# Masked linear attention with FiLM, then a gated Mamba scan

A Trainium2 kernel in raw Bass, and a series of changes to it. Each change is traced through the code, then its result is given.

The kernel runs 64 tiles of 128 tokens through a masked linear-attention block with a FiLM projection, as a five-stage software pipeline in which every engine walks an `iteration(j, u, stages)` of its own in the same order. The residual `x1` and its normalised copy `xh` live in two slots each, and SP stores them to the DRAM tensors `resid` and `normed`. After `attention_over`, a Mamba scan runs over 16 chunks of 4 steps: SP gathers rows of `normed`, the tensor, scalar, vector and GpSimd engines share the work, and `rows` fills the two slots of `yo`, which SP stores to `ssm_out`. Order between engines, and between most dependent instructions of one engine, comes from counting semaphores, with `later` waiting for a tile's own count and `reuse` for the tile that last used a slot. The store semaphores begin with 16 added by the vector engine, and their waits are 16 higher to match.

## The inputs

The reference program's inputs, by name, type and shape:

~~~text
x: float32 [128, 64, 256]
cond_2048: float32 [128, 512]
itok_S_0_1023: int32 [64]
mask_BxS_ik0: int32 [128, 64]
L0_cond_norm_scale: float32 [256]
L0_cond_norm_bias: float32 [256]
L0_cond_Wq: float32 [256, 256]
L0_cond_bq: float32 [256]
L0_cond_Wk: float32 [256, 256]
L0_cond_bk: float32 [256]
L0_cond_Wv: float32 [256, 256]
L0_cond_bv: float32 [256]
L0_cond_film_emb_W: float32 [512, 512]
L0_cond_film_emb_b: float32 [512]
L0_cond_film_norm_scale: float32 [256]
L0_cond_film_norm_bias: float32 [256]
L0_cond_film_out_W: float32 [256, 256]
L0_cond_film_out_b: float32 [256]
L1_cond_W_ada: float32 [512, 768]
L1_cond_b_ada: float32 [768]
L1_cond_gamma: float32 [256]
L1_cond_beta: float32 [256]
L1_cond_W_in: float32 [256, 1024]
L1_cond_conv_w: float32 [512, 1, 4]
L1_cond_conv_b: float32 [512]
L1_cond_W_xp: float32 [512, 96]
L1_cond_W_dt: float32 [64, 512]
L1_cond_b_dt: float32 [512]
L1_cond_A_log: float32 [512, 16]
L1_cond_D_param: float32 [512]
L1_cond_W_out: float32 [512, 256]
~~~

## The kernel

This version passes the check below. Parts that the changes do not touch are left out, as marked.

~~~python
from contextlib import ExitStack
import concourse.bass as bass
from concourse import mybir
ALU = mybir.AluOpType
ACT = mybir.ActivationFunctionType
AX = mybir.AxisListType
F32 = mybir.dt.float32
I32 = mybir.dt.int32
P = 128
BATCH, STEPS, D = 128, 64, 256
COND = 512
HEADS = 16
DH = D // HEADS
FB = D // P
TILES = BATCH * STEPS // P
SEQS = P // STEPS
DI, DS, DTR, TAPS = 512, 16, 64, 4
CB = DI // P
KC = COND // P
T = 4
CHUNKS = STEPS // T
TOK = T * P
ITEMS = DS * T
PAIR = 2 * T
DECAY_BANKS = 3
EPS = 1e-5
XRING = 4
def build(nc, x, cond, itok, mask, norm_scale, norm_bias, Wq, bq, Wk, bk, Wv, bv,
# ... lines 29 to 32 left out
    resid = nc.dram_tensor("resid", (BATCH * STEPS, D), F32, kind="Internal").ap()
    normed = nc.dram_tensor("normed", (BATCH * STEPS, D), F32, kind="Internal").ap()
    ssm_out = nc.dram_tensor("ssm_out", (BATCH, STEPS, D), F32, kind="Internal").ap()
    resid_seq = resid.rearrange("(b t) f -> b t f", t=STEPS)
    normed_seq = normed.rearrange("(b t) f -> b t f", t=STEPS)
    with ExitStack() as ctx:
        def sem(name):
            return ctx.enter_context(nc.semaphore(name))
        def sb(name, shape, stack=ctx, dt=F32):
            return stack.enter_context(nc.sbuf_tensor(name, shape, dt))
# ... lines 43 to 131 left out
        bank = [ctx.enter_context(nc.psum_tensor(f"bank{i}", [P, 512], F32)) for i in range(8)]
        b_xT, b_qvp, b_kT, b_kq, b_at, b_y, b_ynT, b_fo_ps = bank
        y_bank = bank[0:4]
        dec_bank = bank[4:7]
# ... lines 136 to 141 left out
        s_ssm_w = sem("mamba_weights_loaded")
        s_pool = sem("pool_constants")
        s_const = sem("constants_done")
        s_ve = sem("vector_setup")
        s_ae = sem("scalar_setup")
        s_pe = sem("tensor_setup")
        s_step = sem("vector_setup_steps")
        s_apart = sem("waits_apart")
        names = ("x_stats x_meanvar x_rstd x_norm xT_ready xnT_ready qv_ready kT_ready mneg_ready "
                 "k_biased k_max k_shifted k_exp k_sum k_rec k_normed q_max q_shifted q_exp q_sum q_rec v_ready "
                 "kq_turned kq_ready at_half at_ready at_masked y_ready y_scaled y_stats y_meanvar y_rstd y_norm ynT_ready "
                 "film_in film_tanh film_act proj_ready x1_ready x1_stats x1_meanvar x1_rstd xh_ready "
                 "x_plus y_plus x1_plus").split()
        S = {n: sem(n) for n in names}
        s_x1_out = [sem(f"x1_stored{i}") for i in range(2)]
        s_xh_out = [sem(f"xh_stored{i}") for i in range(2)]
        block = ctx.enter_context(nc.Block())
        def apart(eng):
            eng.sem_inc(s_apart, 1)
        def later(eng, s, tile, need=1):
            eng.wait_ge(s, tile + need)
        def reuse(eng, s, tile, slots):
            if not isinstance(tile, int) or tile >= slots:
                eng.wait_ge(s, tile + (1 - slots))
        def attention_iterations(eng, iteration):
            for j in range(4):
                iteration(j, j, [s for s in range(5) if j - s >= 0])
            with eng.Fori(4, TILES - 3, 4) as j0:
                for u in range(4):
                    iteration(j0 + u, u, [0, 1, 2, 3, 4])
            for j in range(TILES, TILES + 4):
                iteration(j, j % 4, [s for s in range(5) if j - s < TILES])
        s_xg = sem("rows_gathered")
        s_side_filled = sem("side_filled")
# ... lines 176 to 192 left out
        s_yo = sem("y_rows_ready")
        s_y_out = [sem(f"y_rows_stored{i}") for i in range(2)]
        s_prep = sem("mamba_constants")
        s_prep_a = sem("mamba_constants_scalar")
# ... lines 197 to 200 left out
        JOBS = ("turn0 turn1 out0 turn2 turn3 out1 z0 z1 z2 z3 "
                "h0 h1 u0 u1 u2 u3 dtr bc dt0 dt1 dt2 dt3 x0 x1 x2 x3").split()
        POSTS, ZS = 6, 4
        PE_SLOT = dict(zip(JOBS, (1, 2, 4, 5, 6, 8, 10, 11, 12, 13,
                                  15, 17, 19, 22, 25, 28, 36, 38, 40, 41, 42, 43, 55, 57, 59, 61)))
        def product(c, job):
            n = JOBS.index(job)
            if isinstance(c, int) and c == -1:
                return n - POSTS - ZS
            if isinstance(c, int) and c == CHUNKS:
                return len(JOBS) * (CHUNKS - 1) + (len(JOBS) - POSTS) + n
            return c * len(JOBS) + (len(JOBS) - POSTS - ZS - POSTS) + n
        def filled(eng, c, job):
            eng.wait_ge(s_side_filled, product(c, job) + 1)
        def moved(eng, c, job):
            eng.wait_ge(s_side_moved, product(c, job) + 1)
        def side_free(eng, c, job):
            n = product(c, job)
            if not isinstance(n, int) or n > 0:
                eng.wait_ge(s_side_moved, n)
        def reached(eng, s, value):
            if not isinstance(value, int) or value > 0:
                eng.wait_ge(s, value)
        def mamba_bodies(eng, body):
            body(-1, 1, False, False, True)
            body(0, 0, False, True, True)
            with eng.Fori(1, CHUNKS - 2, 2) as c0:
                for u in range(2):
                    body(c0 + u, (1 + u) % 2, True, True, True)
            body(CHUNKS - 1, 1, True, True, False)
            body(CHUNKS, 0, True, False, False)
        def item_of(i):
            pair, w = i // PAIR, i % PAIR
            return 2 * pair + w % 2, w // 2
        def attention_over(eng):
            for q in range(2):
                eng.wait_ge(s_x1_out[q], 16 * TILES // 2 + 16)
                eng.wait_ge(s_xh_out[q], 16 * TILES // 2 + 16)
        FIN = 8
        def mamba_sync(sp):
            attention_over(sp)
            sp.wait_ge(s_step, 5)
            def gather(c):
                for t in range(T):
                    row = sp.value_load(order[0:1, bass.ds(c * T + t, 1)], min_val=0, max_val=STEPS - 1)
                    sp.dma_start(xg[:, t:t + 1, :], normed_seq[:, bass.ds(row, 1), :]).then_inc(s_xg, 16)
            gather(0)
            def body(c, par, post, scan, pre):
                if post:
                    for q in range(2):
                        sp.wait_ge(s_yo, (c - 1) * 2 + q + 1)
                        apart(sp)
                        sp.dma_start(ssm_out[:, bass.ds((c - 1) * T + 2 * q, 2), :], yo[:, q, :, :])\
                            .then_inc(s_y_out[q], 16)
                if pre and not (isinstance(c, int) and c + 2 >= CHUNKS):
                    filled(sp, c, "h1")
                    apart(sp)
                    gather(c + 2)
            body(-1, 1, False, False, True)
            body(0, 0, False, True, True)
            with sp.Fori(1, CHUNKS - 4, 2) as c0:
                for u in range(2):
                    body(c0 + u, (1 + u) % 2, True, True, True)
            for c in range(CHUNKS - 3, CHUNKS + 1):
                body(c, c % 2, True, c < CHUNKS, c < CHUNKS - 1)
            for q in range(2):
                sp.wait_ge(s_y_out[q], 16 * CHUNKS + 16)
            def group(g, p):
                for t in range(FIN):
                    row = sp.value_load(order[0:1, bass.ds(g * FIN + t, 1)], min_val=0, max_val=STEPS - 1)
                    sp.dma_start(fin_y[:, p, t:t + 1, :], ssm_out[:, bass.ds(row, 1), :]).then_inc(s_fin_y[p], 16)
                sp.dma_start(fin_r[:, p, :, :], resid_seq[:, bass.ds(g * FIN, FIN), :]).then_inc(s_fin_r[p], 16)
            def store(g, p):
                sp.wait_ge(s_sum, g + 1)
                sp.dma_start(out[:, bass.ds(g * FIN, FIN), :], fin_r[:, p, :, :]).then_inc(s_out, 16)
            group(0, 0)
            for g in range(STEPS // FIN):
                if g + 1 < STEPS // FIN:
                    if g >= 1:
                        sp.wait_ge(s_out, 16 * g)
                    group(g + 1, (g + 1) % 2)
                store(g, g % 2)
            sp.wait_ge(s_out, 16 * (STEPS // FIN))
        def mamba_gpsimd(gp):
            attention_over(gp)
            gp.memset(raw[:, :, 0:(TAPS - 1) * P], 0.0).then_inc(s_carried, 1)
            def make_diag(c, par, n):
                reached(gp, s_read, c * ITEMS + (n // 2 - 2) * PAIR + PAIR - 1 + n % 2)
                if n == 0:
                    moved(gp, c - 1, "bc")
                gp.tensor_tensor(c_diag[:, n % 4, :, :], ident[:, None, :].to_broadcast([P, T, P]),
                                 bc[:, par, :, DS + n:DS + n + 1].to_broadcast([P, T, P]), ALU.mult)\
                    .then_inc(s_cdiag, 1)
            def body(c, par, post, scan, pre):
                for pair in range(DS // 2):
                    for k in range(2):
                        if pair < DS // 2 - 1 and scan:
                            make_diag(c, par, 2 * pair + 2 + k)
                    if pre and pair == 1:
                        gp.wait_ge(s_xg, (c + 2) * 16 * T)
                        gp.tensor_tensor(xg[:, :, :], xg[:, :, :], mod_scale[:, None, :].to_broadcast([P, T, D]),
                                         ALU.mult).then_inc(s_modulated, 1)
                        gp.wait_ge(s_modulated, (c + 1) * 2 + 1)
                        gp.tensor_tensor(xg[:, :, :], xg[:, :, :], mod_shift[:, None, :].to_broadcast([P, T, D]),
                                         ALU.add).then_inc(s_modulated, 1)
                        if not (isinstance(c, int) and c == -1):
                            gp.wait_ge(s_tap, (c + 1) * 3 * CB)
                            apart(gp)
                            gp.tensor_copy(raw[:, :, 0:(TAPS - 1) * P], raw[:, :, TOK:TOK + (TAPS - 1) * P])\
                                .then_inc(s_carried, 1)
                    if pre and pair == 6:
                        gp.wait_ge(s_dt, c + 2)
                        gp.wait_ge(s_xs, c + 2)
                        gp.tensor_tensor(tmp[:, :, :], dtT[:, 1 - par, :, :], xs[:, :, :], ALU.mult)\
                            .then_inc(s_dtxT, 1)
                    if pre and pair == DS // 2 - 1:
                        for k in range(2):
                            make_diag(c + 1, 1 - par, k)
# ... lines 319 to 390 left out
            def body(c, par, post, scan, pre):
                for i in range(ITEMS):
                    if i + 2 < ITEMS:
                        if scan:
                            turn_decay(c, i + 2)
                    elif pre:
                        turn_decay(c + 1, i + 2 - ITEMS)
                    if scan and i in (1, 3, 5, 7):
                        skip_term(c, i // 2)
                    for n, job in enumerate(JOBS):
                        if PE_SLOT[job] == i and (post if n < POSTS else scan if n < POSTS + ZS else pre):
                            fill(c, par, job)
                    if scan and i >= 2:
                        read_state(c, i - 2)
                if scan:
                    read_state(c, ITEMS - 2)
                    read_state(c, ITEMS - 1)
# ... lines 408 to 454 left out
            def body(c, par, post, scan, pre):
                for i in range(ITEMS):
                    n, m = 2 * (i // PAIR + 1) + (i % PAIR) // CB, i % CB
                    if n < DS:
                        if scan:
                            make_decay(c, par, n, m)
                    elif pre:
                        make_decay(c + 1, 1 - par, n - DS, m)
                    for k, job in enumerate(JOBS):
                        if PE_SLOT[job] + 1 == i and job[:3] != "out" and \
                                (post if k < POSTS else scan if k < POSTS + ZS else pre):
                            move(c, par, job)
                    if scan and i == 15:
                        moved(act, c, "z3")
                        act.activation(flat, zs[:, :, :].rearrange("p a b -> p (a b)"), ACT.Tanh, scale=0.5)\
                            .then_inc(s_ztanh, 1)
                    if pre and i == 33:
                        act.wait_ge(s_tap, (c + 2) * 3 * CB)
                        reached(act, s_zs, c + 1)
                        act.activation(flat, xs[:, :, :].rearrange("p a b -> p (a b)"), ACT.Tanh, scale=0.5)\
                            .then_inc(s_xtanh, 1)
                    if pre and i == 45:
                        v = dtT[:, 1 - par, :, :].rearrange("p a b -> p (a b)")
                        moved(act, c, "dt3")
                        act.wait_ge(s_xs, c + 2)
                        act.activation(flat, v, ACT.Abs).then_inc(s_softexp, 1)
                        act.wait_ge(s_softexp, (c + 1) * 3 + 1)
                        act.activation(flat, flat, ACT.Exp, scale=-1.0).then_inc(s_softexp, 1)
                        act.wait_ge(s_softexp, (c + 1) * 3 + 2)
                        act.activation(flat, flat, ACT.Ln, bias=1.0).then_inc(s_softexp, 1)
            mamba_bodies(act, body)
        def mamba_vector(ve):
            attention_over(ve)
            ve.wait_ge(s_ssm_w, 16 * 6)
            ve.tensor_scalar(w_xp[:, :, 0:DTR], w_xp[:, :, 0:DTR], 0.5, None, ALU.mult).then_inc(s_step, 1)
            ve.tensor_scalar(w_xp[:, :, DTR:DTR + DS], w_xp[:, :, DTR:DTR + DS], 0.25, None, ALU.mult)\
                .then_inc(s_step, 1)
            ve.tensor_scalar(w_xp[:, :, DTR + DS:], w_xp[:, :, DTR + DS:], 0.5, None, ALU.mult).then_inc(s_step, 1)
            for m in range(CB):
                ve.tensor_scalar(d_diag[:, m, :], ident[:, :], d_col[:, m:m + 1], 0.5, ALU.mult, ALU.mult)\
                    .then_inc(s_step, 1)
            ve.wait_ge(s_prep_a, 1)
            ve.tensor_scalar(decay_rate[:, :, :], decay_rate[:, :, :], -1.0, None, ALU.mult).then_inc(s_step, 1)
            ve.memset(state[:, :, :], 0.0).then_inc(s_step, 1)
            ve.wait_ge(s_step, 19 + 9)
            ve.sem_inc(s_prep, 1)
            def keep_state(c, i):
                n, t = item_of(i)
                h = state[:, n, :] if t == 0 else fresh[:, n % 2, (t - 1) % 2, :]
                ve.wait_ge(s_turned, c * ITEMS + i + 1)
                reached(ve, s_state, c * ITEMS + i - 1)
                ve.tensor_tensor(dec_bank[i % DECAY_BANKS][:, :], dec_bank[i % DECAY_BANKS][:, :], h, ALU.mult)\
                    .then_inc(s_kept, 1)
            def feed_state(c, par, i):
                n, t = item_of(i)
                h = state[:, n, :] if t == T - 1 else fresh[:, n % 2, t % 2, :]
                if i < PAIR and i % 2 == 0:
                    moved(ve, c - 1, f"x{t}")
                ve.wait_ge(s_kept, c * ITEMS + i + 1)
                reached(ve, s_read, c * ITEMS + i - (PAIR if t % 2 else 4) + 1)
                ve.scalar_tensor_tensor(h, dtx[:, par, t, :], bc[:, par, t, n:n + 1], dec_bank[i % DECAY_BANKS][:, :],
                                        ALU.mult, ALU.add).then_inc(s_state, 1)
            def rows(c, q):
                filled(ve, c, f"out{q}")
                ve.wait_ge(s_y_out[q], c * 16)
                ve.tensor_tensor(yo[:, q, :, :], side[:, :].rearrange("p (a b) -> p a b", b=D),
                                 mod_gate[:, None, :].to_broadcast([P, 2, D]), ALU.mult).then_inc(s_side_moved, 1)
                moved(ve, c, f"out{q}")
                ve.sem_inc(s_yo, 1)
            def body(c, par, post, scan, pre):
                if post:
                    ve.wait_ge(s_read, c * ITEMS)
                    ve.wait_ge(s_zs, c)
                    for t in range(T):
                        ve.tensor_tensor(zs[:, t, :], y_bank[t][:, :], zs[:, t, :], ALU.mult).then_inc(s_gated, 1)
                for i in range(0, ITEMS, 2):
                    if scan:
                        keep_state(c, i)
                        keep_state(c, i + 1)
                        feed_state(c, par, i)
                        feed_state(c, par, i + 1)
                    if post and i == 4:
                        rows(c, 0)
                    if post and i == 8:
                        rows(c, 1)
                    if scan and i == 18:
                        ve.wait_ge(s_ztanh, c + 1)
                        zf = zs[:, :, :].rearrange("p a b -> p (a b)")
                        ve.scalar_tensor_tensor(zf, tmp[:, :, :].rearrange("p a b -> p (a b)"), 1.0, zf,
                                                ALU.add, ALU.mult).then_inc(s_zs, 1)
                    if pre and i in (20, 24, 26, 30):
                        m = (20, 24, 26, 30).index(i)
                        ve.wait_ge(s_tap0, (c + 1) * CB + m + 1)
                        for k in range(TAPS - 1):
                            if k:
                                ve.wait_ge(s_tap, (c + 1) * 3 * CB + 3 * m + k)
                            ve.scalar_tensor_tensor(xs[:, m, :], raw[:, m, k * P:k * P + TOK], taps[:, m, k:k + 1],
                                                    xs[:, m, :], ALU.mult, ALU.add).then_inc(s_tap, 1)
                    if pre and i == 34:
                        ve.wait_ge(s_xtanh, c + 2)
                        xf = xs[:, :, :].rearrange("p a b -> p (a b)")
                        ve.scalar_tensor_tensor(xf, tmp[:, :, :].rearrange("p a b -> p (a b)"), 1.0, xf,
                                                ALU.add, ALU.mult).then_inc(s_xs, 1)
                    if pre and i == 50:
                        ve.wait_ge(s_softexp, (c + 2) * 3)
                        v = dtT[:, 1 - par, :, :].rearrange("p a b -> p (a b)")
                        ve.scalar_tensor_tensor(v, v, 0.0, tmp[:, :, :].rearrange("p a b -> p (a b)"),
                                                ALU.max, ALU.add).then_inc(s_dt, 1)
            mamba_bodies(ve, body)
            for g in range(STEPS // FIN):
# ... lines 565 to 569 left out
        def _(sp):
            with nc.allow_non_contiguous_dma(reason="short per-feature vectors"):
                for dst, src in ((ns_col, norm_scale), (nb_col, norm_bias), (bk_col, bk),
                                 (fns_col, film_norm_scale), (fnb_col, film_norm_bias), (fb_col, film_b),
                                 (conv_bias, conv_b), (dt_bias, b_dt), (d_col, D_param)):
                    sp.dma_start(dst, src.rearrange("(c p) -> p c", p=P)).then_inc(s_cols, 16)
            sp.dma_start(cond_s[:, :], cond).then_inc(s_cond, 16)
            sp.dma_start(film_w[:, :, :], film_W.rearrange("(c p) n -> p c n", p=P)).then_inc(s_cond, 16)
            sp.dma_start(ada_w[:, :, :], W_ada.rearrange("(c p) n -> p c n", p=P)).then_inc(s_cond, 16)
            sp.dma_start(b_mod[:, :], b_ada.rearrange("(a n) -> a n", a=1)).then_inc(s_cond, 16)
            sp.dma_start(gamma_bc[:, :], gamma.rearrange("(a n) -> a n", a=1).to_broadcast([P, D])).then_inc(s_cond, 16)
            sp.dma_start(beta_bc[:, :], beta.rearrange("(a n) -> a n", a=1).to_broadcast([P, D])).then_inc(s_cond, 16)
            sp.dma_start(mask_i[:, :], mask_flat.rearrange("(k p) -> k p", p=P)).then_inc(s_cond, 16)
            sp.dma_start(order_i[:, :], itok.rearrange("(a n) -> a n", a=1)).then_inc(s_cond, 16)
            for dst, src in ((w_qv[:, :, 0:D], Wq), (w_qv[:, :, D:2 * D], Wv), (w_k[:, :, :], Wk),
                             (w_fo[:, :, :], film_out_W)):
                sp.dma_start(dst, src.rearrange("(c p) n -> p c n", p=P)).then_inc(s_attn_w, 16)
            for dst, src in ((b_qv[:, 0:D], bq), (b_qv[:, D:2 * D], bv), (b_fo[:, :], film_out_b)):
                sp.dma_start(dst, src.rearrange("(a n) -> a n", a=1)).then_inc(s_attn_w, 16)
            def iteration(j, u, stages):
                if 0 in stages:
                    reuse(sp, S["x1_ready"], j, XRING)
                    apart(sp)
                    sp.dma_start(xt[:, u, :], x_tok[bass.ts(j, P), :]).then_inc(s_x[u], 16)
                    reuse(sp, S["mneg_ready"], j, 2)
                    apart(sp)
                    sp.dma_start(mask_bc[:, u % 2, :],
                                 mask_flat[bass.ts(j, P)].rearrange("(a n) -> a n", a=1).to_broadcast([P, P]))\
                        .then_inc(s_mk[u % 2], 16)
                if 4 in stages:
                    k, p = j - 4, u % 2
                    later(sp, S["x1_ready"], k)
                    apart(sp)
                    sp.dma_start(resid[bass.ts(k, P), :], x1[:, p, :]).then_inc(s_x1_out[p], 16)
                    later(sp, S["xh_ready"], k)
                    apart(sp)
                    sp.dma_start(normed[bass.ts(k, P), :], xh[:, p, :]).then_inc(s_xh_out[p], 16)
                if isinstance(j, int) and j == 3:
                    for dst, src in ((w_in[:, :, :], W_in), (w_xp[:, :, :], W_xp), (w_out[:, :, :], W_out)):
                        sp.dma_start(dst, src.rearrange("(c p) n -> p c n", p=P)).then_inc(s_ssm_w, 16)
                    sp.dma_start(w_dt[:, :], W_dt).then_inc(s_ssm_w, 16)
                    sp.dma_start(decay_rate[:, :, :], A_log.rearrange("(c p) n -> p c n", p=P)).then_inc(s_ssm_w, 16)
                    sp.dma_start(taps[:, :, :], conv_w.rearrange("(c p) o k -> p c (o k)", p=P)).then_inc(s_ssm_w, 16)
            attention_iterations(sp, iteration)
            mamba_sync(sp)
        @block.gpsimd
        def _(gp):
            gp.memset(ident[:, :], 0.0).then_inc(s_pool, 1)
            gp.memset(head_mask[:, :, :], 1.0).then_inc(s_pool, 1)
            gp.memset(half_pow[:, :], -0.5).then_inc(s_pool, 1)
            gp.memset(ones_row[:, :], 1.0).then_inc(s_pool, 1)
            gp.wait_ge(s_pool, 4)
            gp.affine_select(out=ident[:, :], in_=ident[:, :], compare_op=ALU.not_equal, fill=1.0, base=0,
                             pattern=[[-1, P]], channel_multiplier=1).then_inc(s_pool, 1)
            hm = head_mask[:, :, :].rearrange("p a (g c) -> p a g c", c=DH)
            gp.affine_select(out=hm, in_=hm, compare_op=ALU.is_ge, fill=0.0, base=0,
                             pattern=[[0, 4], [-DH, P // DH], [0, DH]], channel_multiplier=1).then_inc(s_pool, 1)
            gp.wait_ge(s_pool, 6)
            gp.affine_select(out=hm, in_=hm, compare_op=ALU.is_ge, fill=0.0, base=DH - 1,
                             pattern=[[0, 4], [DH, P // DH], [0, DH]], channel_multiplier=-1).then_inc(s_pool, 1)
            gp.wait_ge(s_pool, 7)
            def rsqrt(norm, slot, tile, meanvar, plus, done):
                later(gp, S[meanvar], tile)
                apart(gp)
                gp.tensor_scalar(rstd[:, norm, slot, 1:2], mv[:, norm, slot, 1:2], EPS, None, ALU.add)\
                    .then_inc(S[plus], 1)
                later(gp, S[plus], tile)
                gp.tensor_tensor(rstd[:, norm, slot, 0:1], rstd[:, norm, slot, 1:2], half_pow[:, :], ALU.pow)\
                    .then_inc(S[done], 1)
            def iteration(j, u, stages):
                if 0 in stages:
                    rsqrt(0, u % 2, j, "x_meanvar", "x_plus", "x_rstd")
                if 2 in stages:
                    rsqrt(1, u % 2, j - 2, "y_meanvar", "y_plus", "y_rstd")
                if 3 in stages:
                    rsqrt(2, (u + 1) % 2, j - 3, "x1_meanvar", "x1_plus", "x1_rstd")
            attention_iterations(gp, iteration)
            mamba_gpsimd(gp)
        @block.tensor
        def _(pe):
            pe.wait_ge(s_pool, 7)
            pe.wait_ge(s_ve, 1)
            for c in range(KC):
                mm = pe.transpose(bank[0][:, c * P:(c + 1) * P], cond_s[:, c * P:(c + 1) * P], ident[:, :])
            mm.then_inc(s_pe, 1)
            pe.wait_ge(s_ve, 2)
            pe.transpose(bank[1][:, 0:TILES], mask_f[:, :], ident[0:STEPS, 0:STEPS]).then_inc(s_pe, 1)
            pe.wait_ge(s_ae, 2)
            for m in range(4):
# ... lines 659 to 676 left out
            def iteration(j, u, stages):
# ... lines 678 to 693 left out
                if 2 in stages:
                    later(pe, S["at_half"], j - 2)
                    heads_product(p2, 1).then_inc(S["at_ready"], 1)
                if 1 in stages:
                    k = j - 1
                    reuse(pe, S["v_ready"], k, 1)
                    pe.matmul(b_qvp[:, :], ones_row[:, :], b_qv[:, :], start=True, stop=False)
                    for c in range(FB):
                        mm = pe.matmul(b_qvp[:, :], xnT[:, p1, c, :], w_qv[:, c, :], start=False, stop=(c == FB - 1))
                    mm.then_inc(S["qv_ready"], 1)
                if 2 in stages:
                    k = j - 2
                    later(pe, S["at_masked"], k)
                    reuse(pe, S["y_scaled"], k, 1)
                    for i in range(4):
                        q, h = i // FB, i % FB
                        mm = pe.matmul(b_y[q * STEPS:(q + 1) * STEPS, h * P:(h + 1) * P],
                                       kq[:, p2, D + h * P + q * STEPS:D + h * P + (q + 1) * STEPS],
                                       attnT[:, i, :], start=True, stop=True)
                    mm.then_inc(S["y_ready"], 1)
                if 0 in stages:
                    later(pe, S["x_norm"], j)
# ... lines 716 to 738 left out
                if 2 in stages:
                    k = j - 2
                    later(pe, S["y_norm"], k)
                    reuse(pe, S["film_in"], k, 1)
                    for c in range(FB):
                        mm = pe.transpose(b_ynT[:, c * P:(c + 1) * P], yn[:, c * P:(c + 1) * P], ident[:, :])
# ... lines 745 to 748 left out
        def _(act):
            act.wait_ge(s_cond, 16 * 8)
            act.activation(cond_t[:, :], cond_s[:, :], ACT.Tanh, scale=0.5).then_inc(s_ae, 1)
            act.wait_ge(s_pe, 1)
            act.activation(cond_T[:, :, :].rearrange("p a b -> p (a b)"), bank[0][:, :], ACT.Copy).then_inc(s_ae, 1)
            def iteration(j, u, stages):
                p0, p1 = u % 2, (u - 1) % 2
                if 3 in stages:
                    later(act, S["film_in"], j - 3)
                    reuse(act, S["film_act"], j - 3, 1)
                    act.activation(fth[:, :], fu[:, :], ACT.Tanh, scale=0.5).then_inc(S["film_tanh"], 1)
                if 1 in stages:
                    k = j - 1
                    later(act, S["k_shifted"], k)
                    kk = kT[:, p1, :, :].rearrange("p a b -> p (a b)")
                    act.activation(kk, kk, ACT.Exp).then_inc(S["k_exp"], 1)
                    later(act, S["q_shifted"], k)
                    act.activation(qe[:, p1, :], qe[:, p1, :], ACT.Exp).then_inc(S["q_exp"], 1)
                    reuse(act, S["at_ready"], k, 2)
                    act.activation(vt[:, p1, :], b_qvp[:, D:2 * D], ACT.Copy, scale=keep[:, bass.ds(k, 1)])\
                        .then_inc(S["v_ready"], 1)
                if 0 in stages:
                    later(act, S["xT_ready"], j)
                    reuse(act, S["qv_ready"], j, 2)
                    for c in range(FB):
                        ins = act.activation(xnT[:, p0, c, :], b_xT[:, c * P:(c + 1) * P], ACT.Identity,
                                             scale=ns_col[:, c:c + 1], bias=nb_col[:, c:c + 1])
                    ins.then_inc(S["xnT_ready"], 1)
                if 1 in stages:
                    k = j - 1
                    later(act, S["kq_turned"], k)
                    reuse(act, S["y_ready"], k, 2)
                    act.activation(kq[:, p1, :], b_kq[:, :], ACT.Copy).then_inc(S["kq_ready"], 1)
            act.wait_ge(s_const, 1)
            attention_iterations(act, iteration)
            mamba_scalar(act)
        @block.vector
        def _(ve):
            for q in range(2):
                for stored in (s_x1_out[q], s_xh_out[q], s_y_out[q]):
                    ve.sem_inc(stored, 16)
            ve.wait_ge(s_ae, 1)
            ve.scalar_tensor_tensor(cond_t[:, :], cond_t[:, :], 1.0, cond_s[:, :], ALU.add, ALU.mult)\
                .then_inc(s_step, 1)
            ve.wait_ge(s_step, 1)
            ve.tensor_scalar(cond_s[:, :], cond_t[:, :], 0.5, None, ALU.mult).then_inc(s_ve, 1)
            ve.tensor_scalar(mask_f[:, :], mask_i[:, :], 1.0, None, ALU.not_equal).then_inc(s_ve, 1)
            ve.tensor_copy(order_f[:, 0, :], order_i[:, :]).then_inc(s_step, 1)
            ve.wait_ge(s_step, 2)
            ve.tensor_scalar(order_f[:, 1, :], order_f[:, 0, :], 0.0, float(STEPS), ALU.is_lt, ALU.mult)\
                .then_inc(s_step, 1)
            ve.wait_ge(s_step, 3)
            ve.tensor_tensor(order_f[:, 0, :], order_f[:, 0, :], order_f[:, 1, :], ALU.add).then_inc(s_step, 1)
            ve.wait_ge(s_step, 4)
            ve.tensor_scalar(order[:, :], order_f[:, 0, :], 0.0, float(STEPS - 1), ALU.max, ALU.min)\
                .then_inc(s_step, 1)
            ve.wait_ge(s_pe, 2)
            ve.tensor_copy(keep[:, :], bank[1][:, 0:TILES]).then_inc(s_step, 1)
            ve.wait_ge(s_pe, 3)
            ve.wait_ge(s_cols, 16 * 9)
            for c in range(FB):
                ve.tensor_scalar(film_s[:, c, :], bank[2][:, c * P:(c + 1) * P], fb_col[:, c:c + 1], 1.0,
                                 ALU.add, ALU.add).then_inc(s_step, 1)
                ve.tensor_scalar(film_t[:, c, :], bank[2][:, (2 + c) * P:(3 + c) * P], fb_col[:, 2 + c:3 + c], None,
                                 ALU.add).then_inc(s_step, 1)
            ve.wait_ge(s_step, 10)
# ... lines 815 to 818 left out
            for c in range(FB):
                ve.tensor_scalar(film_s[:, c, :], film_s[:, c, :], fns_col[:, c:c + 1], None, ALU.mult)\
                    .then_inc(s_step, 1)
            ve.wait_ge(s_pe, 4)
            ve.scalar_tensor_tensor(mod_scale[:, :], bank[3][:, D:2 * D], 1.0, gamma_bc[:, :], ALU.add, ALU.mult)\
                .then_inc(s_step, 1)
            ve.scalar_tensor_tensor(mod_shift[:, :], bank[3][:, D:2 * D], 1.0, beta_bc[:, :], ALU.add, ALU.mult)\
                .then_inc(s_step, 1)
            ve.tensor_scalar(mod_gate[:, :], bank[4][:, 0:D], 0.5, None, ALU.mult).then_inc(s_step, 1)
            ve.wait_ge(s_step, 17)
            ve.tensor_tensor(mod_shift[:, :], bank[3][:, 0:D], mod_shift[:, :], ALU.add).then_inc(s_step, 1)
            ve.wait_ge(s_attn_w, 16 * 7)
            ve.tensor_scalar(w_fo[:, :, :], w_fo[:, :, :], 0.5, None, ALU.mult).then_inc(s_step, 1)
            ve.wait_ge(s_step, 19)
            ve.wait_ge(s_pool, 7)
            ve.sem_inc(s_const, 1)
            def norm(src, slot, p, tile, stats_done, meanvar_done):
                ve.bn_stats(stats[:, slot, :], src).then_inc(S[stats_done], 1)
                later(ve, S[stats_done], tile)
                apart(ve)
                ve.bn_aggr(mv[:, slot, p, :], stats[:, slot, :]).then_inc(S[meanvar_done], 1)
            def iteration(j, u, stages):
                p0, p1, p2, p3 = u % 2, (u - 1) % 2, (u - 2) % 2, (u - 3) % 2
                j1, j2, j3, j4 = j - 1, j - 2, j - 3, j - 4
                if 4 in stages:
                    later(ve, S["x1_rstd"], j4)
                    ve.wait_ge(s_xh_out[p0], (j4 - p0) * 8 + 16)
                    ve.tensor_scalar(xh[:, p0, :], x1[:, p0, :], mv[:, 2, p0, 0:1], rstd[:, 2, p0, 0:1],
                                     ALU.subtract, ALU.mult).then_inc(S["xh_ready"], 1)
                if 0 in stages:
                    ve.wait_ge(s_x[u], (j - u) * 4 + 16)
                    norm(xt[:, u, :], 0, p0, j, "x_stats", "x_meanvar")
                if 2 in stages:
                    later(ve, S["at_ready"], j2)
                    reuse(ve, S["y_ready"], j2, 1)
                    ve.tensor_tensor(attnT[:, :, :].rearrange("p a b -> p (a b)"), b_at[:, :],
                                     head_mask[:, :, :].rearrange("p a b -> p (a b)"), ALU.mult)\
                        .then_inc(S["at_masked"], 1)
                if 3 in stages:
                    later(ve, S["ynT_ready"], j3)
                    reuse(ve, S["film_act"], j3, 1)
                    for c in range(FB):
                        for q in range(SEQS):
                            a = c * P + q * STEPS
                            ins = ve.tensor_scalar(fu[:, a:a + STEPS], b_ynT[:, a:a + STEPS],
                                                   film_s[:, c, bass.ds(j3 * SEQS + q, 1)],
                                                   film_t[:, c, bass.ds(j3 * SEQS + q, 1)], ALU.mult, ALU.add)
                    ins.then_inc(S["film_in"], 1)
                if 1 in stages:
                    kk = kT[:, p1, :, :]
                    later(ve, S["kT_ready"], j1)
                    reuse(ve, S["kq_turned"], j1, 2)
                    for c in range(FB):
                        ins = ve.scalar_tensor_tensor(kk[:, c * SEQS:(c + 1) * SEQS, :].rearrange("p a b -> p (a b)"),
                                                      b_kT[:, c * P:(c + 1) * P], bk_col[:, c:c + 1], mneg[:, p1, :],
                                                      ALU.add, ALU.add)
                    ins.then_inc(S["k_biased"], 1)
                    later(ve, S["k_biased"], j1)
                    ve.tensor_reduce(kmax[:, :], kk, AX.X, ALU.max).then_inc(S["k_max"], 1)
                    later(ve, S["qv_ready"], j1)
                    qps = b_qvp[:, 0:D].rearrange("p (h e) -> p h e", e=DH)
                    ve.tensor_reduce(qmax[:, :], qps, AX.X, ALU.max).then_inc(S["q_max"], 1)
                    later(ve, S["k_max"], j1)
                    ve.tensor_tensor(kk, kk, kmax[:, :, None].to_broadcast([P, FB * SEQS, STEPS]), ALU.subtract)\
                        .then_inc(S["k_shifted"], 1)
                    later(ve, S["q_max"], j1)
                    ve.tensor_tensor(qe[:, p1, :].rearrange("p (h e) -> p h e", e=DH), qps,
                                     qmax[:, :, None].to_broadcast([P, HEADS, DH]), ALU.subtract)\
                        .then_inc(S["q_shifted"], 1)
                if 0 in stages:
                    later(ve, S["x_rstd"], j)
                    reuse(ve, S["xT_ready"], j, 1)
                    ve.tensor_scalar(xn[:, :], xt[:, u, :], mv[:, 0, p0, 0:1], rstd[:, 0, p0, 0:1],
                                     ALU.subtract, ALU.mult).then_inc(S["x_norm"], 1)
                    ve.wait_ge(s_mk[p0], (j - p0) * 8 + 16)
                    ve.tensor_scalar(mneg[:, p0, :], mask_bc[:, p0, :], 1.0, -1e30, ALU.is_equal, ALU.mult)\
                        .then_inc(S["mneg_ready"], 1)
                if 3 in stages:
                    later(ve, S["film_tanh"], j3)
                    reuse(ve, S["proj_ready"], j3, 1)
                    ve.scalar_tensor_tensor(fs[:, :, :].rearrange("p a b -> p (a b)"), fth[:, :], 1.0, fu[:, :],
                                            ALU.add, ALU.mult).then_inc(S["film_act"], 1)
                if 2 in stages:
                    later(ve, S["y_ready"], j2)
                    ve.tensor_tensor(yt[:, :].rearrange("p (h e) -> p h e", e=DH),
                                     b_y[:, 0:D].rearrange("p (h e) -> p h e", e=DH),
                                     qrec[:, (u - 2) % 4, :, None].to_broadcast([P, HEADS, DH]), ALU.mult)\
                        .then_inc(S["y_scaled"], 1)
                    later(ve, S["y_scaled"], j2)
                    norm(yt[:, :], 1, p2, j2, "y_stats", "y_meanvar")
                if 1 in stages:
                    later(ve, S["k_exp"], j1)
                    ve.tensor_reduce(ksum[:, :], kk, AX.X, ALU.add).then_inc(S["k_sum"], 1)
                    later(ve, S["q_exp"], j1)
                    ve.tensor_reduce(qsum[:, :], qe[:, p1, :].rearrange("p (h e) -> p h e", e=DH), AX.X, ALU.add)\
                        .then_inc(S["q_sum"], 1)
                    later(ve, S["k_sum"], j1)
                    ve.reciprocal(krec[:, :], ksum[:, :]).then_inc(S["k_rec"], 1)
                    later(ve, S["q_sum"], j1)
                    ve.reciprocal(qrec[:, (u - 1) % 4, :], qsum[:, :]).then_inc(S["q_rec"], 1)
                    later(ve, S["k_rec"], j1)
                    ve.tensor_tensor(kk, kk, krec[:, :, None].to_broadcast([P, FB * SEQS, STEPS]), ALU.mult)\
                        .then_inc(S["k_normed"], 1)
                if 2 in stages:
                    later(ve, S["y_rstd"], j2)
                    reuse(ve, S["ynT_ready"], j2, 1)
                    ve.tensor_scalar(yn[:, :], yt[:, :], mv[:, 1, p2, 0:1], rstd[:, 1, p2, 0:1],
                                     ALU.subtract, ALU.mult).then_inc(S["y_norm"], 1)
                if 3 in stages:
                    later(ve, S["proj_ready"], j3)
                    ve.wait_ge(s_x1_out[p3], (j3 - p3) * 8 + 16)
                    ve.tensor_tensor(x1[:, p3, :], b_fo_ps[:, 0:D], xt[:, (u - 3) % 4, :], ALU.add)\
                        .then_inc(S["x1_ready"], 1)
                    later(ve, S["x1_ready"], j3)
                    norm(x1[:, p3, :], 2, p3, j3, "x1_stats", "x1_meanvar")
            attention_iterations(ve, iteration)
            mamba_vector(ve)
_INS = ['x', 'cond_2048', 'itok_S_0_1023', 'mask_BxS_ik0', 'L0_cond_norm_scale', 'L0_cond_norm_bias',
        'L0_cond_Wq', 'L0_cond_bq', 'L0_cond_Wk', 'L0_cond_bk', 'L0_cond_Wv', 'L0_cond_bv',
        'L0_cond_film_emb_W', 'L0_cond_film_emb_b', 'L0_cond_film_norm_scale', 'L0_cond_film_norm_bias',
        'L0_cond_film_out_W', 'L0_cond_film_out_b', 'L1_cond_W_ada', 'L1_cond_b_ada', 'L1_cond_gamma',
        'L1_cond_beta', 'L1_cond_W_in', 'L1_cond_conv_w', 'L1_cond_conv_b', 'L1_cond_W_xp', 'L1_cond_W_dt',
        'L1_cond_b_dt', 'L1_cond_A_log', 'L1_cond_D_param', 'L1_cond_W_out']
_OUTS = [((BATCH, STEPS, D), 'float32')]
def kernel(**inputs):
# ... lines 944 to 949 left out
    for name in _INS:
        a = _np.ascontiguousarray(inputs[name])
        arrays[f"in_{name}_dram"] = a
        args.append(nc.dram_tensor(f"in_{name}_dram", a.shape, _mybir.dt.from_np(a.dtype), kind="ExternalInput").ap())
    for i, (shape, dtype) in enumerate(_OUTS):
        dt = _mybir.dt.from_np(_np.dtype(dtype))
        args.append(nc.dram_tensor(f"out_{i}_dram", shape, dt, kind="ExternalOutput").ap())
# ... lines 957 to 961 left out
~~~

## The check

Each version is built for the chip and then run in the instruction-level simulator with its race detector on. The run must end, and the outputs must be finite and agree with the reference within bounds. A version can fail by a data race (a PSUM bank conflict among them), a semaphore race, a deadlock, NaN or inf, wrong values, a read of memory that it has not written, or a refusal by the build. The simulator fills memory that was never written with NaN and refuses most reads of bytes that still belong to an earlier tile.

## Change 1, to the kernel above

~~~diff
--- before.py
+++ after.py
@@ -881,10 +881,12 @@
                     later(ve, S["k_max"], j1)
                     ve.tensor_tensor(kk, kk, kmax[:, :, None].to_broadcast([P, FB * SEQS, STEPS]), ALU.subtract)\
                         .then_inc(S["k_shifted"], 1)
-                    later(ve, S["q_max"], j1)
-                    ve.tensor_tensor(qe[:, p1, :].rearrange("p (h e) -> p h e", e=DH), qps,
-                                     qmax[:, :, None].to_broadcast([P, HEADS, DH]), ALU.subtract)\
-                        .then_inc(S["q_shifted"], 1)
+                if 2 in stages:
+                    later(ve, S["at_ready"], j2)
+                    reuse(ve, S["y_ready"], j2, 1)
+                    ve.tensor_tensor(attnT[:, :, :].rearrange("p a b -> p (a b)"), b_at[:, :],
+                                     head_mask[:, :, :].rearrange("p a b -> p (a b)"), ALU.mult)\
+                        .then_inc(S["at_masked"], 1)
                 if 0 in stages:
                     later(ve, S["x_rstd"], j)
                     reuse(ve, S["xT_ready"], j, 1)
@@ -898,6 +900,14 @@
                     reuse(ve, S["proj_ready"], j3, 1)
                     ve.scalar_tensor_tensor(fs[:, :, :].rearrange("p a b -> p (a b)"), fth[:, :], 1.0, fu[:, :],
                                             ALU.add, ALU.mult).then_inc(S["film_act"], 1)
+                if 1 in stages:
+                    later(ve, S["qv_ready"], j1)
+                    qps = b_qvp[:, 0:D].rearrange("p (h e) -> p h e", e=DH)
+                    ve.tensor_reduce(qmax[:, :], qps, AX.X, ALU.max).then_inc(S["q_max"], 1)
+                    later(ve, S["q_max"], j1)
+                    ve.tensor_tensor(qe[:, p1, :].rearrange("p (h e) -> p h e", e=DH), qps,
+                                     qmax[:, :, None].to_broadcast([P, HEADS, DH]), ALU.subtract)\
+                        .then_inc(S["q_shifted"], 1)
                 if 2 in stages:
                     later(ve, S["y_ready"], j2)
                     ve.tensor_tensor(yt[:, :].rearrange("p (h e) -> p h e", e=DH),
~~~

The change adds a second multiply of `b_at` into `attnT` and a second reduce into `qmax`, and moves the `q_shifted` subtraction after `film_act`. Two things are to be checked: whether `at_masked` reaches a tile's count only when `attnT` holds that tile and is not written again while the tensor engine reads it, and whether `q_max` reaches its count only after the matching `qmax` is written.

The multiply near the top of `iteration` stays, so each tile now raises `at_masked` twice. After tile 0 the count is 2, which is what `later(pe, S["at_masked"], k)` asks for tile 1, so the tensor engine can read `attnT` before tile 1 is in it. At `j2 = 0` the second multiply's `reuse(ve, S["y_ready"], j2, 1)` emits no wait either. This place fails, but stage 2 first runs at `j = 2`.

At `j = 1` the stages are 0 and 1. The reduce that stays writes `qmax` and raises `q_max` to 1. The waits that follow are on `k_max`, raised by the vector reduce in front of it, and on `x_rstd`, `xT_ready` and `s_mk`, raised elsewhere. Then the added reduce waits on `qv_ready`, already met, and writes `qmax` again. `later(ve, S["q_max"], j1)` stands behind this second write.

No semaphore orders the two writes, so this data race is met first. Both reduces compute the same maxima, so `qmax` on a chip would be unharmed; the `attnT` fault could do harm.

Verdict: it fails with a data race.

Result: the version failed with a data race.

~~~text
RaceCondition: Single-core race (core 0)
WRITE(qmax) without proper synchronization with prior op WRITE(qmax) which is DVE instruction #31, but this WRITE is only synchronized with DVE instructions through #30.
Prior Instruction I-7200 : DVE TensorReduce wait:S[qv_ready]>=1 out=[dt.float32@qmax_set:[[16, 128], [1, 16]]] in=[dt.float32@bank1_set:[[512, 128], [16, 16], [1, 16]]] op=AluOpType.max axis=AxisListType.X  update:S[q_max]++1
Current Instruction I-7209 : DVE TensorReduce wait:S[qv_ready]>=1 out=[dt.float32@qmax_set:[[16, 128], [1, 16]]] in=[dt.float32@bank1_set:[[512, 128], [16, 16], [1, 16]]] op=AluOpType.max axis=AxisListType.X  update:S[q_max]++1
~~~

## Change 2, to the kernel above

This one passes the check and is taken as given; a later change starts from it.

~~~diff
--- before.py
+++ after.py
@@ -157,7 +157,7 @@
         s_xh_out = [sem(f"xh_stored{i}") for i in range(2)]
         block = ctx.enter_context(nc.Block())
         def apart(eng):
-            eng.sem_inc(s_apart, 1)
+            eng.wait_ge(s_pool, 1)
         def later(eng, s, tile, need=1):
             eng.wait_ge(s, tile + need)
         def reuse(eng, s, tile, slots):
@@ -234,8 +234,8 @@
             return 2 * pair + w % 2, w // 2
         def attention_over(eng):
             for q in range(2):
-                eng.wait_ge(s_x1_out[q], 16 * TILES // 2 + 16)
-                eng.wait_ge(s_xh_out[q], 16 * TILES // 2 + 16)
+                eng.wait_ge(s_x1_out[q], 16 * TILES // 2)
+                eng.wait_ge(s_xh_out[q], 16 * TILES // 2)
         FIN = 8
         def mamba_sync(sp):
             attention_over(sp)
@@ -264,7 +264,7 @@
             for c in range(CHUNKS - 3, CHUNKS + 1):
                 body(c, c % 2, True, c < CHUNKS, c < CHUNKS - 1)
             for q in range(2):
-                sp.wait_ge(s_y_out[q], 16 * CHUNKS + 16)
+                sp.wait_ge(s_y_out[q], 16 * CHUNKS)
             def group(g, p):
                 for t in range(FIN):
                     row = sp.value_load(order[0:1, bass.ds(g * FIN + t, 1)], min_val=0, max_val=STEPS - 1)
@@ -516,7 +516,7 @@
                                         ALU.mult, ALU.add).then_inc(s_state, 1)
             def rows(c, q):
                 filled(ve, c, f"out{q}")
-                ve.wait_ge(s_y_out[q], c * 16)
+                reached(ve, s_y_out[q], (c - 1) * 16)
                 ve.tensor_tensor(yo[:, q, :, :], side[:, :].rearrange("p (a b) -> p a b", b=D),
                                  mod_gate[:, None, :].to_broadcast([P, 2, D]), ALU.mult).then_inc(s_side_moved, 1)
                 moved(ve, c, f"out{q}")
@@ -784,9 +784,6 @@
             mamba_scalar(act)
         @block.vector
         def _(ve):
-            for q in range(2):
-                for stored in (s_x1_out[q], s_xh_out[q], s_y_out[q]):
-                    ve.sem_inc(stored, 16)
             ve.wait_ge(s_ae, 1)
             ve.scalar_tensor_tensor(cond_t[:, :], cond_t[:, :], 1.0, cond_s[:, :], ALU.add, ALU.mult)\
                 .then_inc(s_step, 1)
@@ -842,7 +839,8 @@
                 j1, j2, j3, j4 = j - 1, j - 2, j - 3, j - 4
                 if 4 in stages:
                     later(ve, S["x1_rstd"], j4)
-                    ve.wait_ge(s_xh_out[p0], (j4 - p0) * 8 + 16)
+                    if not isinstance(j4, int) or j4 >= 2:
+                        ve.wait_ge(s_xh_out[p0], (j4 - p0) * 8)
                     ve.tensor_scalar(xh[:, p0, :], x1[:, p0, :], mv[:, 2, p0, 0:1], rstd[:, 2, p0, 0:1],
                                      ALU.subtract, ALU.mult).then_inc(S["xh_ready"], 1)
                 if 0 in stages:
@@ -926,7 +924,8 @@
                                      ALU.subtract, ALU.mult).then_inc(S["y_norm"], 1)
                 if 3 in stages:
                     later(ve, S["proj_ready"], j3)
-                    ve.wait_ge(s_x1_out[p3], (j3 - p3) * 8 + 16)
+                    if not isinstance(j3, int) or j3 >= 2:
+                        ve.wait_ge(s_x1_out[p3], (j3 - p3) * 8)
                     ve.tensor_tensor(x1[:, p3, :], b_fo_ps[:, 0:D], xt[:, (u - 3) % 4, :], ALU.add)\
                         .then_inc(S["x1_ready"], 1)
                     later(ve, S["x1_ready"], j3)
~~~

## Change 3, on top of change 2

This one passes the check and is taken as given; a later change starts from it.

~~~diff
--- before.py
+++ after.py
@@ -157,7 +157,7 @@
         s_xh_out = [sem(f"xh_stored{i}") for i in range(2)]
         block = ctx.enter_context(nc.Block())
         def apart(eng):
-            eng.wait_ge(s_pool, 1)
+            eng.sem_inc(s_apart, 1)
         def later(eng, s, tile, need=1):
             eng.wait_ge(s, tile + need)
         def reuse(eng, s, tile, slots):
~~~

## Change 4, on top of change 3

~~~diff
--- before.py
+++ after.py
@@ -516,7 +516,7 @@
                                         ALU.mult, ALU.add).then_inc(s_state, 1)
             def rows(c, q):
                 filled(ve, c, f"out{q}")
-                reached(ve, s_y_out[q], (c - 1) * 16)
+                ve.wait_ge(s_y_out[q], c * 16)
                 ve.tensor_tensor(yo[:, q, :, :], side[:, :].rearrange("p (a b) -> p a b", b=D),
                                  mod_gate[:, None, :].to_broadcast([P, 2, D]), ALU.mult).then_inc(s_side_moved, 1)
                 moved(ve, c, f"out{q}")
~~~

The change makes `rows` wait for `s_y_out[q]` to reach `c * 16` instead of `(c - 1) * 16`, with no initial increment on that semaphore. Two things are to be checked: whether `yo[:, q]` is overwritten only after its previous store has completed, and whether the stores that must bring `s_y_out[q]` to `c * 16` can all be issued before this call of `rows` signals `s_yo`.

`yo[:, q, :, :]` is written by `rows` and read by SP's store to `ssm_out`, which adds 16 to `s_y_out[q]`. When `rows(c, q)` begins, c - 1 calls have filled that slot before, so its previous store brings the count to `(c - 1) * 16`. Waiting for `c * 16` includes that store, so no overwrite could come early.

The bodies for c = -1 and c = 0 have `post` False, so the first call is `rows(1, 0)`. There `s_y_out[0]` is 0 and the wait asks for 16. SP's store in its body for c = 1, q = 0 would add that 16, but in front of it `sp.wait_ge(s_yo, (c - 1) * 2 + q + 1)` asks `s_yo` for 1. The 1 comes from `ve.sem_inc(s_yo, 1)`, the last line of the same `rows(1, 0)`, behind the multiply that the wait holds.

Both streams run in order: the vector engine needs SP's store, and SP needs the vector engine's signal. The circle closes in a deadlock; the held multiply also keeps back its increment of `s_side_moved`.

Verdict: it deadlocks.

Result: the version deadlocked.

~~~text
DeadlockException: Deadlock detected!
simulate(): machine quiescent with 7 timeline(s) still parked — deadlock:
  Core 0: DVE waits for SP, SP waits for DVE.
  The program has branches, so an instruction said to be still to come may never run.
  Core 0: DVE is stuck at I-8400 (TensorTensor, kernel.py:520): y_rows_stored0 (Sem190) is 0 and must be >= 16. SP I-445 (DMACopy, kernel.py:253) would add 16, but comes 2 instructions after I-438, where SP is stuck; 5 more instructions would add to it.
  Core 0: SP is stuck at I-438 (EventSemaphore, just before kernel.py:253): y_rows_ready (Sem189) is 0 and must be >= 1. DVE I-8402 (EventSemaphore, just before kernel.py:506) would add 1, but comes 1 instruction after I-8400, where DVE is stuck; 7 more instructions would add to it.
[cut]
~~~

## Change 5, to the kernel above

~~~diff
--- before.py
+++ after.py
@@ -842,7 +842,8 @@
                 j1, j2, j3, j4 = j - 1, j - 2, j - 3, j - 4
                 if 4 in stages:
                     later(ve, S["x1_rstd"], j4)
-                    ve.wait_ge(s_xh_out[p0], (j4 - p0) * 8 + 16)
+                    if not isinstance(j4, int) or j4 >= 2:
+                        ve.wait_ge(s_xh_out[p0], (j4 - p0) * 8)
                     ve.tensor_scalar(xh[:, p0, :], x1[:, p0, :], mv[:, 2, p0, 0:1], rstd[:, 2, p0, 0:1],
                                      ALU.subtract, ALU.mult).then_inc(S["xh_ready"], 1)
                 if 0 in stages:
~~~

The change lowers the vector engine's wait on `s_xh_out` by 16 and adds a skip for an int `j4` below 2, keeping the initial increments. Two things are to be checked: whether the first two writes of `xh` need no wait on a store, and whether `s_xh_out[p0]` at `(j4 - p0) * 8` implies that the store of tile `j4 - 2` from `xh[:, p0, :]` has completed.

Tile 0 reaches stage 4 at `j = 4` and tile 1 at `j = 5`, inside the `Fori`, where `j4` is not an int; the wait stands but asks for 0. SP stores from a slot only after `later(sp, S["xh_ready"], k)`, so neither slot has a store before its first write. That place holds.

The vector engine still adds 16 to `s_xh_out` at the start. So `(j4 - p0) * 8` implies (j4 - p0) / 2 - 1 stores, the last of tile `j4 - 4`. SP sends tile `j4 - 2` in its iteration `j4 + 2`. The load of tile `j4 + 3` follows on the same queue and 16 engines, and the vector engine awaits it on `s_x[u]` before writing `xh`. By "DMA: Bandwidth & Descriptors" in the Trainium skill, the store has then finished reading.

This cover ends with load 63, at `j4 = 60`. For `j4 = 61`, at `j = 65`, the store of tile 59 left SP after that load. The lowered count names 29 stores, through tile 57, and tile 59's is the 30th. The write of `xh[:, 1, :]` is unordered against that DMA's read, a data race.

Verdict: it fails with a data race.

Result: the version failed with a data race.

~~~text
RaceCondition: Single-core race (core 0)
WRITE(xh) without proper synchronization with prior op READ(xh) that updates xh_stored1 to 496, but this WRITE only waited on xh_stored1 >= 480. The prior op is SDMA packets on HWDGE queue of SP (qSPDynamicHW) engines 0,1,2,3,4,5,6,7,8,9,10,11,12,13,14,15 (#277 on engine 0).
Prior Instruction I-222 :  SP DMACopy out=[dt.float32@normed_set:R[SP_tmp_217][[256, 128], [1, 256]], R64[SP_bcreg1_lo:SP_bcreg1_hi]] in=[dt.float32@xh_set+256:[[512, 128], [1, 256]], R64[SP_bcreg1_lo:SP_bcreg1_hi]] queue=qSPDynamicHW mode=Copy oob_is_err=True cce_op=AluOpType.bypass single_packet=False ant_dge_precooked=True  update:S[xh_stored1]+=16
[cut]
~~~

## Change 6, to the kernel above

~~~diff
--- before.py
+++ after.py
@@ -234,8 +234,8 @@
             return 2 * pair + w % 2, w // 2
         def attention_over(eng):
             for q in range(2):
-                eng.wait_ge(s_x1_out[q], 16 * TILES // 2 + 16)
-                eng.wait_ge(s_xh_out[q], 16 * TILES // 2 + 16)
+                eng.wait_ge(s_x1_out[q], 16 * TILES // 2)
+                eng.wait_ge(s_xh_out[q], 16 * TILES // 2)
         FIN = 8
         def mamba_sync(sp):
             attention_over(sp)
@@ -248,8 +248,8 @@
             def body(c, par, post, scan, pre):
                 if post:
                     for q in range(2):
+                        apart(sp)
                         sp.wait_ge(s_yo, (c - 1) * 2 + q + 1)
-                        apart(sp)
                         sp.dma_start(ssm_out[:, bass.ds((c - 1) * T + 2 * q, 2), :], yo[:, q, :, :])\
                             .then_inc(s_y_out[q], 16)
                 if pre and not (isinstance(c, int) and c + 2 >= CHUNKS):
~~~

The change lowers the waits in `attention_over` by 16, keeping the initial increments, and moves `apart` before the wait on `s_yo` in `mamba_sync`. Two things are to be checked: whether each store of `yo` still starts only after `s_yo` reaches its count, and whether passing `attention_over` implies that the last stores of `x1` and `xh` to `resid` and `normed` have landed.

In `mamba_sync`, `apart(sp)` adds 1 to `s_apart` and waits for nothing. `sp.wait_ge(s_yo, (c - 1) * 2 + q + 1)` now stands directly before the `dma_start`, with the same count. SP takes them in order, so each store of `yo` still starts after `rows` has signalled its slot. That place holds.

The vector engine still adds 16 to each store semaphore at the start, and each parity has 32 tiles, so a finished `s_x1_out` or `s_xh_out` reads 528. The lowered wait asks for `16 * TILES // 2` = 512, which is the first 16 plus 31 stores. The last store of each slot, of tile 62 or 63, is not implied, for `x1` and `xh` alike.

SP then waits only for `s_step` at 5, met during setup, and runs `gather(0)`. Its source `normed_seq[:, bass.ds(row, 1), :]` takes one row from all 128 sequences; tile 62 holds sequences 124 and 125. The gather follows the store on SP's queue, but "DMA: Bandwidth & Descriptors" in the Trainium skill says a queue does not order a read behind an earlier DMA's write. The read of `normed` races with that store.

Verdict: it fails with a data race.

Result: the version failed with a data race.

~~~text
RaceCondition: Single-core race (core 0)
READ(normed) without proper synchronization with prior op WRITE(normed) that updates xh_stored0 to 528, but this READ only waited on xh_stored0 >= 512. Both are SDMA packets (numbered per (queue, engine) ring, over the whole run, in the order their producers registered them): prior is packets on HWDGE queue of SP (qSPDynamicHW) engines 0,1,2,3,4,5,6,7,8,9,10,11,12,13,14,15 (#283 on engine 0); current is packets on HWDGE queue of SP (qSPDynamicHW) engines 0,1,2,3,4,5,6,7,8,9,10,11,12,13,14,15 (#286 on engine 0): the two DMAs spray these bytes over their engines differently (or the simulator doe [cut]
[cut]
~~~
